# A change to a kernel

A Trainium2 kernel in Tile for eight cores. Each change is traced through the code before it is run; then its result is given, and at the end why.

## The inputs

From the reference program:

~~~python
kernel_name = 'mk_decoder_preln_d1_seqx_r4_36b8fe'
~~~

The reference program's inputs, by name, type and shape, before any split over the cores:

~~~text
x: bfloat16 [32, 256, 256]
ctx_768: bfloat16 [32, 77, 192]
L0_attn_Wq: bfloat16 [64, 256]
L0_attn_Wk: bfloat16 [64, 256]
L0_attn_Wphi: bfloat16 [64]
L0_attn_Wy_w: bfloat16 [256, 256]
L0_attn_Wy_b: bfloat16 [256]
L0_attn_We_w: bfloat16 [256, 64]
L0_attn_We_b: bfloat16 [256]
L0_xattn_Wq: bfloat16 [256, 256]
L0_xattn_bq: bfloat16 [256]
L0_xattn_Wk: bfloat16 [192, 256]
L0_xattn_bk: bfloat16 [256]
L0_xattn_Wv: bfloat16 [192, 256]
L0_xattn_bv: bfloat16 [256]
L0_xattn_Wo: bfloat16 [256, 256]
L0_xattn_bo: bfloat16 [256]
L0_ffn_Wr: bfloat16 [256, 8]
L0_ffn_br: bfloat16 [8]
L0_ffn_W1: bfloat16 [8, 256, 512]
L0_ffn_b1: bfloat16 [8, 512]
L0_ffn_W2: bfloat16 [8, 512, 256]
L0_ffn_b2: bfloat16 [8, 256]
~~~

## The kernel

This version passes the check below.

~~~python
import numpy as np
import ml_dtypes
import concourse.tile as tile
from concourse import mybir
BF = mybir.dt.bfloat16
F32 = mybir.dt.float32
ALU = mybir.AluOpType
AF = mybir.ActivationFunctionType
AX = mybir.AxisListType
CORES = ("core_a", "core_b", "hbm")
NB = 4
C = 256
A = 64
NK = 77
CH = 16
NPOOL = 8
def input_shard_spec():
    return {"x": (CORES, None, None), "ctx_768": (CORES, None, None)}
def _np_consts():
    ident = np.eye(128, dtype=np.float32)
    gm = np.zeros((128, 128), np.float32)
    for g in range(2):
        gm[g * 64:(g + 1) * 64, g::2] = 1.0
    hm = np.zeros((128, 8), np.float32)
    for h in range(8):
        hm[h * 16:(h + 1) * 16, h] = 1.0
    negE = np.zeros((16, 16, NK), np.float32)
    for h in range(16):
        negE[h, h, :] = -1.0
    selE = np.zeros((8, 8, 128), np.float32)
    for e in range(8):
        selE[e, e, :] = 1.0
    iota8 = np.tile(np.arange(8, dtype=np.float32), (128, 1))
    return ident, gm, hm, negE, selE, iota8
def kernel(tc, ins, outs):
    nc = tc.nc
    out = outs[0]
    V, S, G, T, SY = nc.vector, nc.scalar, nc.gpsimd, nc.tensor, nc.sync
    ident_n, gm_n, hm_n, negE_n, selE_n, iota_n = _np_consts()
    b16 = ml_dtypes.bfloat16
    def inl(name, arr, dt=b16):
        return nc.inline_tensor(np.ascontiguousarray(arr.astype(dt)), name=name)
    from contextlib import ExitStack
    with ExitStack() as st:
        E = st.enter_context
        cp = E(tc.sbuf_pool(name="const", bufs=1))
        wk = E(tc.sbuf_pool(name="work", bufs=2))
        zp = E(tc.sbuf_pool(name="zp", bufs=3))
        ep = E(tc.sbuf_pool(name="ep", bufs=4))
        etp = E(tc.sbuf_pool(name="etp", bufs=5))
        w3 = E(tc.sbuf_pool(name="w3", bufs=3))
        hp = E(tc.sbuf_pool(name="hp", bufs=1))
        p_tr = E(tc.psum_pool(name="p_tr", bufs=2))
        p_s = E(tc.psum_pool(name="p_s", bufs=1))
        p_a = E(tc.psum_pool(name="p_a", bufs=1))
        p_b = E(tc.psum_pool(name="p_b", bufs=1))
        p_y = E(tc.psum_pool(name="p_y", bufs=1))
        p_big = E(tc.psum_pool(name="p_big", bufs=2))
        def small(shape, dt, name, pool=None):
            return (pool or p_a).tile(shape, dt, name=name, tag="m")
        def cload(name, arr, shape, dt=BF, ndt=b16, eng=None):
            t = cp.tile(list(shape), dt, name=name)
            d = inl(name + "_d", arr, ndt)
            (eng or SY).dma_start(out=t[:], in_=d[:])
            return t
        ident = cload("ident", ident_n, (128, 128))
        identf = cload("identf", ident_n, (128, 128), F32, np.float32)
        xb = []
        for b in range(NB):
            t = cp.tile([128, 2, C], BF, name=f"xb{b}")
            SY.dma_start(out=t[:], in_=ins["x"][b].rearrange("(t p) c -> p t c", p=128))
            xb.append(t)
        wqk = cp.tile([128, C], BF, name="wqk")
        SY.dma_start(out=wqk[0:64, :], in_=ins["L0_attn_Wq"][:, :])
        SY.dma_start(out=wqk[64:128, :], in_=ins["L0_attn_Wk"][:, :])
        wy = cp.tile([128, 2, C], BF, name="wy")
        SY.dma_start(out=wy[:], in_=ins["L0_attn_Wy_w"][:, :].rearrange("(t p) c -> p t c", p=128))
        we = cp.tile([128, 2, 2, A], BF, name="we")
        for g in range(2):
            SY.dma_start(out=we[:, :, g, :], in_=ins["L0_attn_We_w"][:, :].rearrange("(t p) a -> p t a", p=128))
        wsel = cp.tile([128, 32], BF, name="wsel")
        V.memset(wsel[:], 0.0)
        SY.dma_start(out=wsel[0:64, 0:1], in_=ins["L0_attn_Wphi"][:].rearrange("(a o) -> a o", o=1))
        SY.dma_start(out=wsel[64:128, 1:2], in_=ins["L0_attn_Wphi"][:].rearrange("(a o) -> a o", o=1))
        yb = cp.tile([2, C], BF, name="yb")
        SY.dma_start(out=yb[0:1, :], in_=ins["L0_attn_Wy_b"][:].rearrange("(o c) -> o c", o=1))
        SY.dma_start(out=yb[1:2, :], in_=ins["L0_attn_We_b"][:].rearrange("(o c) -> o c", o=1))
        gm = cload("gm", gm_n, (128, 128))
        hm = cload("hm", hm_n, (128, 8))
        negE = cload("negE", negE_n, (16, 16, NK))
        selE = cload("selE", selE_n, (8, 8, 128))
        iota8 = cload("iota8", iota_n, (128, 8), F32, np.float32)
        xwq = cp.tile([128, 2, C], BF, name="xwq")
        SY.dma_start(out=xwq[:], in_=ins["L0_xattn_Wq"][:, :].rearrange("(t p) c -> p t c", p=128))
        xwk = cp.tile([96, 2, C], BF, name="xwk")
        SY.dma_start(out=xwk[:], in_=ins["L0_xattn_Wk"][:, :].rearrange("(t p) c -> p t c", p=96))
        xwv = cp.tile([96, 2, C], BF, name="xwv")
        SY.dma_start(out=xwv[:], in_=ins["L0_xattn_Wv"][:, :].rearrange("(t p) c -> p t c", p=96))
        xwo = cp.tile([128, 2, C], BF, name="xwo")
        SY.dma_start(out=xwo[:], in_=ins["L0_xattn_Wo"][:, :].rearrange("(t p) c -> p t c", p=128))
        cols = cp.tile([128, 3, 2], BF, name="cols")
        for k, nm in enumerate(("L0_xattn_bq", "L0_xattn_bk", "L0_xattn_bv")):
            for t_ in range(2):
                SY.dma_start(out=cols[:, k, t_:t_ + 1], in_=ins[nm][t_ * 128:(t_ + 1) * 128].rearrange("(p o) -> p o", o=1))
        bo = cp.tile([1, C], BF, name="bo")
        SY.dma_start(out=bo[:], in_=ins["L0_xattn_bo"][:].rearrange("(o c) -> o c", o=1))
        ctx = cp.tile([NK, NB, 192], BF, name="ctx")
        SY.dma_start(out=ctx[:], in_=ins["ctx_768"][:, :, :].rearrange("b k d -> k b d"))
        wr = cp.tile([128, 2, 8], BF, name="wr")
        SY.dma_start(out=wr[:], in_=ins["L0_ffn_Wr"][:, :].rearrange("(t p) e -> p t e", p=128))
        brr = cp.tile([1, 8], BF, name="brr")
        SY.dma_start(out=brr[:], in_=ins["L0_ffn_br"][:].rearrange("(o c) -> o c", o=1))
        b2 = cp.tile([8, C], BF, name="b2")
        SY.dma_start(out=b2[:], in_=ins["L0_ffn_b2"][:, :])
        w1 = cp.tile([128, 8, 2, 512], BF, name="w1")
        w2 = cp.tile([128, 8, 4, C], BF, name="w2")
        ones_row = cp.tile([2, 128], BF, name="ones_row")
        V.memset(ones_row[:], 1.0)
        cneg = cp.tile([128, 128], BF, name="cneg")
        V.memset(cneg[:], -0.5e-4)
        epsq = cp.tile([128, 1], F32, name="epsq")
        V.memset(epsq[:], 1e-8)
        epsln = cp.tile([128, 2], F32, name="epsln")
        V.memset(epsln[:], 1e-5)
        mhalf = cp.tile([128, 2], F32, name="mhalf")
        V.memset(mhalf[:], -0.5)
        mone = cp.tile([128, 1], F32, name="mone")
        V.memset(mone[:], -1.0)
        wqT = cp.tile([128, 2, 2, A], BF, name="wqT")
        wkT = cp.tile([128, 2, 2, A], BF, name="wkT")
        for cc in range(2):
            ps = small([128, 128], BF, "ps_w")
            T.transpose(ps[:], wqk[:, cc * 128:(cc + 1) * 128], ident[:])
            for g in range(2):
                V.tensor_copy(wqT[:, cc, g, :], ps[:, 0:64])
                V.tensor_copy(wkT[:, cc, g, :], ps[:, 64:128])
        wyT = cp.tile([128, 2, C], BF, name="wyT")
        for dt_ in range(2):
            for cc in range(2):
                ps = small([128, 128], BF, "ps_w")
                T.transpose(ps[:], wy[:, dt_, cc * 128:(cc + 1) * 128], ident[:])
                V.tensor_copy(wyT[:, cc, dt_ * 128:(dt_ + 1) * 128], ps[:])
        weT = cp.tile([128, C], BF, name="weT")
        for ct in range(2):
            ps = small([128, 128], BF, "ps_w")
            T.transpose(ps[:], we[:, ct].rearrange("p g a -> p (g a)"), ident[:])
            V.tensor_copy(weT[:, ct * 128:(ct + 1) * 128], ps[:])
        ball = cp.tile([128, C], F32, name="ball")
        ps = small([128, C], F32, "ps_w")
        T.matmul(ps[:], lhsT=cneg[:], rhs=weT[:], start=True, stop=False)
        T.matmul(ps[:], lhsT=ones_row[0:2, 0:128], rhs=yb[:], start=False, stop=True)
        V.tensor_copy(ball[:], ps[:])
        colsf = cp.tile([128, 3, 2], F32, name="colsf")
        V.tensor_copy(colsf[:], cols[:])
        bqs = cp.tile([128, 2], F32, name="bqs")
        V.tensor_scalar(out=bqs[:], in0=cols[:, 0, :], scalar1=0.25, scalar2=None, op0=ALU.mult)
        bo2 = cp.tile([1, C], BF, name="bo2")
        ps = small([1, C], F32, "ps_w")
        for cc in range(2):
            T.matmul(ps[:], lhsT=cols[:, 2, cc:cc + 1], rhs=xwo[:, cc, :], start=(cc == 0), stop=False)
        T.matmul(ps[:], lhsT=ones_row[0:1, 0:1], rhs=bo[:], start=False, stop=True)
        V.tensor_copy(bo2[:], ps[:])
        def layernorm(src, dst, nm):
            st_ = wk.tile([128, 6], F32, name=f"st{nm}", tag="ln_st")
            mv = wk.tile([128, 2], F32, name=f"mv{nm}", tag="ln_mv")
            rs = wk.tile([128, 1], F32, name=f"rs{nm}", tag="ln_rs")
            mr = wk.tile([128, 1], F32, name=f"mr{nm}", tag="ln_mr")
            V.bn_stats(out=st_[:], in_=src)
            V.bn_aggr(out=mv[:], in_=st_[:])
            G.tensor_tensor(out=rs[:], in0=mv[:, 1:2], in1=epsln[:, 0:1], op=ALU.add)
            G.tensor_tensor(out=rs[:], in0=rs[:], in1=mhalf[:, 0:1], op=ALU.pow)
            G.tensor_tensor(out=mr[:], in0=mv[:, 0:1], in1=rs[:], op=ALU.mult)
            G.tensor_tensor(out=mr[:], in0=mr[:], in1=mone[:], op=ALU.mult)
            G.tensor_scalar(out=dst, in0=src, scalar1=rs[:, 0:1], scalar2=mr[:, 0:1], op0=ALU.mult, op1=ALU.add)
        def transp(src, pool=None):
            ps = small([128, 2, 128], BF, "ps_t", pool)
            for cc in range(2):
                T.transpose(ps[:, cc, :], src[:, cc * 128:(cc + 1) * 128], ident[:])
            return ps
        kbd = {}
        vaug = {}
        qkv = {}
        x1s = {}
        sTs = {}
        eTs = {}
        every = [nc.dram_tensor(f"every{n}", [8, 128, C], BF) for n in range(2 * NB)]
        def stage_w(e):
            SY.dma_start(out=w1[:, e], in_=ins["L0_ffn_W1"][e].rearrange("(t p) f -> p t f", p=128))
            SY.dma_start(out=w2[:, e], in_=ins["L0_ffn_W2"][e].rearrange("(t p) c -> p t c", p=128))
            r = wk.tile([128, 512], BF, name="w1row", tag="w1row")
            SY.dma_start(out=r[:], in_=ins["L0_ffn_W1"][e, 255:256, :].to_broadcast([128, 512]))
            yield
            yield
            V.tensor_tensor(out=w1[:, e], in0=w1[:, e], in1=r[:, None, :].to_broadcast([128, 2, 512]), op=ALU.subtract)
            SY.dma_start(out=w1[127:128, e, 1, :], in_=ins["L0_ffn_b1"][e:e + 1, :])
            yield
        def stage_kv(b):
            ps = small([96, 2, NK + 1], BF, "ps_c", p_y)
            for t_ in range(2):
                T.transpose(ps[:, t_, 0:NK], ctx[:, b, t_ * 96:(t_ + 1) * 96], ident[0:NK, 0:NK])
            yield
            cT = wk.tile([96, 2, NK], BF, name="cT")
            V.tensor_copy(cT[:], ps[:, :, 0:NK])
            kT = wk.tile([128, 2, NK], BF, name="kT")
            ps_ = small([128, 2 * NK + C], F32, "ps_k", p_y)
            ps = ps_[:, 0:2 * NK].rearrange("p (h k) -> p h k", k=NK)
            for hh in range(2):
                for t_ in range(2):
                    T.matmul(ps[:, hh, :], lhsT=xwk[:, t_, hh * 128:(hh + 1) * 128], rhs=cT[:, t_, :], start=(t_ == 0), stop=(t_ == 1))
            psv = ps_[0:NK, 2 * NK:2 * NK + C]
            for t_ in range(2):
                T.matmul(psv, lhsT=cT[:, t_, :], rhs=xwv[:, t_, :], start=(t_ == 0), stop=(t_ == 1))
            yield
            for hh in range(2):
                V.tensor_scalar(out=kT[:, hh, :], in0=ps[:, hh, :], scalar1=colsf[:, 1, hh:hh + 1], scalar2=None, op0=ALU.add)
            va = wk.tile([NK, 16, 17], BF, name="va")
            V.memset(va[:, :, 16:17], 1.0)
            V.tensor_copy(va[:, :, 0:16], psv.rearrange("k (h d) -> k h d", d=16))
            vaug[b] = va
            yield
            kb = wk.tile([128, 2, 8, NK], BF, name="kbd")
            for hh in range(2):
                G.tensor_tensor(out=kb[:, hh], in0=kT[:, hh, None, :].to_broadcast([128, 8, NK]),
                                in1=hm[:, :, None].to_broadcast([128, 8, NK]), op=ALU.mult)
                yield
            kbd[b] = kb
        def stage_a(b):
            xT = wk.tile([128, 2, 2, 128], BF, name="xT1")
            xns = []
            for t_ in range(2):
                xn = wk.tile([128, C], BF, name="xn1")
                layernorm(xb[b][:, t_, :], xn[:], "1")
                xns.append(xn)
            yield
            yield
            for t_ in range(2):
                ps = transp(xns[t_], p_y)
                yield
                V.tensor_copy(xT[:, :, t_, :], ps[:])
            xf = xT[:].rearrange("p c t n -> p c (t n)")
            psqk = small([128, 2, C], F32, "ps_q", p_y)
            psq, psk = psqk[:, 0, :], psqk[:, 1, :]
            for cc in range(2):
                T.matmul(psq, lhsT=wqT[:, cc].rearrange("p g a -> p (g a)"), rhs=xf[:, cc, :], start=(cc == 0), stop=(cc == 1))
            for cc in range(2):
                T.matmul(psk, lhsT=wkT[:, cc].rearrange("p g a -> p (g a)"), rhs=xf[:, cc, :], start=(cc == 0), stop=(cc == 1))
            yield
            qf = wk.tile([128, 128], F32, name="qf")
            kk = wk.tile([128, C], BF, name="kk")
            V.tensor_copy(kk[:], psk)
            for g in range(2):
                V.tensor_copy(qf[g * 64:(g + 1) * 64, :], psq[g * 64:(g + 1) * 64, :].rearrange("p (i g) -> p i g", g=2)[:, :, g])
            vy = w3.tile([128, 2, C], BF, name="vy")
            qkv[b] = (qf, kk, vy)
            ps = small([128, 2, C], F32, "ps_vy", p_y)
            for jt in range(2):
                for cc in range(2):
                    T.matmul(ps[:, jt, :], lhsT=xf[:, cc, jt * 128:(jt + 1) * 128], rhs=wyT[:, cc, :], start=(cc == 0), stop=(cc == 1))
            yield
            V.tensor_tensor(out=vy[:], in0=ps[:], in1=ball[:, None, :].to_broadcast([128, 2, C]), op=ALU.add)
        NU = 2 * NB
        NCK = 64 // CH
        zs, es = {}, {}
        def make_z(c):
            n, ck = divmod(c, NCK)
            b, u = divmod(n, 2)
            qf, kk, _ = qkv[b]
            p0 = u * 64 + ck * CH
            z = zp.tile([128, CH, C], BF, name="z")
            zs[c] = z
            nd = (CH - NPOOL) // 4
            for st_ in range(4):
                if st_ * 4 < NPOOL:
                    h = st_ * 4
                    G.tensor_tensor(out=z[:, h:h + 4, :], in0=kk[:, None, :].to_broadcast([128, 4, C]),
                                    in1=qf[:, p0 + h:p0 + h + 4, None].to_broadcast([128, 4, C]), op=ALU.add)
                for h in range(NPOOL + st_ * nd, NPOOL + (st_ + 1) * nd):
                    V.tensor_scalar(out=z[:, h, :], in0=kk[:], scalar1=qf[:, p0 + h:p0 + h + 1], scalar2=0.0, op0=ALU.add, op1=ALU.max)
                if st_ == 3:
                    V.tensor_scalar(out=z[:, 0:NPOOL, :], in0=z[:, 0:NPOOL, :], scalar1=0.0, scalar2=None, op0=ALU.max)
                yield
        def sqrt(c):
            z = zs.pop(c)
            e = ep.tile([128, CH, 2, 128], BF, name="e")
            es[c] = e
            S.activation(e[:].rearrange("p a b c -> p (a b c)"), z[:].rearrange("p a b -> p (a b)"), AF.Sqrt, bias=epsq[:, 0:1])
        def el_pe(n, k):
            if k == 0:
                sTs[n] = p_s.tile([128, 2, 160], F32, name="sT")
                eTs[n] = []
            ck, g4 = divmod(k, CH // 4)
            if g4 == 0:
                eTs[n].append(etp.tile([128, CH, 2, 128], BF, name="eT"))
            e, eT, sT = es[n * NCK + ck], eTs[n][ck], sTs[n]
            tr = p_tr.tile([128, 4, 2, 128], BF, name="tr")
            for kk_ in range(4):
                h = g4 * 4 + kk_
                pl = ck * CH + h
                for jh in range(2):
                    T.transpose(tr[:, kk_, jh, :], e[:, h, jh, :], ident[:])
                    T.matmul(sT[:, jh, 2 * pl:2 * pl + 32], lhsT=e[:, h, jh, :], rhs=wsel[:], start=True, stop=True)
            def evac(on_act=False):
                dst = eT[:, g4 * 4:g4 * 4 + 4].rearrange("p a b c -> p (a b c)")
                src = tr[:].rearrange("p a b c -> p (a b c)")
                V.tensor_copy(dst, src)
            return evac
        def stage_sm(n):
            b, u = divmod(n, 2)
            sS = wk.tile([128, 2, 128], F32, name="sS")
            V.tensor_copy(sS[:], sTs[n][:, :, 0:128])
            sI = small([128, 2, 128], F32, "sI")
            for jh in range(2):
                T.transpose(sI[:, jh, :], sS[:, jh, :], identf[:])
            yield
            nm = wk.tile([128, 1], F32, name="nm")
            V.tensor_reduce(out=nm[:], in_=sI[:].rearrange("p a b -> p (a b)"), axis=AX.X, op=ALU.max, negate=True)
            ex = wk.tile([128, 2, 128], BF, name="ex")
            den = wk.tile([128, 1], F32, name="den")
            S.activation(ex[:].rearrange("p a b -> p (a b)"), sI[:].rearrange("p a b -> p (a b)"), AF.Exp, bias=nm[:, 0:1], accum_out=den[:])
            yield "exp"
            rden = wk.tile([128, 1], F32, name="rden")
            V.tensor_scalar(out=rden[:], in0=den[:], scalar1=1e-9, scalar2=None, op0=ALU.add)
            V.reciprocal(out=rden[:], in_=rden[:])
            xTp = small([128, 2, 128], BF, "xTp")
            for jh in range(2):
                T.transpose(xTp[:, jh, :], ex[:, jh, :], ident[:])
            yield
            exT = wk.tile([128, 2, 160], BF, name="exT")
            V.memset(exT[:, :, 128:160], 0.0)
            V.tensor_copy(exT[:, :, 0:128], xTp[:])
            pe = small([128, 160], F32, "pe")
            for pl in range(64):
                for jh in range(2):
                    T.matmul(pe[:, 2 * pl:2 * pl + 32], lhsT=eTs[n][pl // CH][:, pl % CH, jh, :], rhs=exT[:, jh, 2 * pl:2 * pl + 32], start=(jh == 0), stop=(jh == 1))
                if pl % 16 == 15:
                    yield
            vy = qkv[b][2]
            E2 = wk.tile([128, 128], BF, name="E2")
            V.tensor_tensor(out=E2[:], in0=pe[:, 0:128], in1=gm[:], op=ALU.mult)
            ps = small([128, C], F32, "ps_o")
            for jh in range(2):
                T.matmul(ps[:], lhsT=exT[:, jh, 0:128], rhs=vy[:, jh, :], start=(jh == 0), stop=False)
            T.matmul(ps[:], lhsT=E2[:], rhs=weT[:], start=False, stop=True)
            yield
            x1 = w3.tile([128, C], F32, name="x1")
            V.scalar_tensor_tensor(out=x1[:], in0=ps[:], scalar=rden[:, 0:1], in1=xb[b][:, u, :], op0=ALU.mult, op1=ALU.add)
            x1s[n] = x1
            xn = wk.tile([128, C], BF, name="xn2")
            layernorm(x1[:], xn[:], "2")
            yield
            yield
            pt = transp(xn)
            yield
            xT = wk.tile([128, 2, 128], BF, name="xT2")
            V.tensor_copy(xT[:], pt[:])
            ps = small([128, 2, 128], F32, "ps_xq")
            for hh in range(2):
                for cc in range(2):
                    T.matmul(ps[:, hh, :], lhsT=xwq[:, cc, hh * 128:(hh + 1) * 128], rhs=xT[:, cc, :], start=(cc == 0), stop=(cc == 1))
            yield
            qT = wk.tile([128, 2, 128], BF, name="qT")
            for hh in range(2):
                V.tensor_scalar(out=qT[:, hh, :], in0=ps[:, hh, :], scalar1=0.25, scalar2=bqs[:, hh:hh + 1], op0=ALU.mult, op1=ALU.add)
            mq = wk.tile([128, 16], BF, name="mq")
            for hh in range(2):
                pss = []
                for h4 in range(2):
                    ps = p_big.tile([128, 4, NK], F32, name="ps_sm", tag="big")
                    T.matmul(ps[:], lhsT=qT[:, hh, :], rhs=kbd[b][:, hh, h4 * 4:h4 * 4 + 4, :], start=True, stop=True)
                    pss.append(ps)
                yield
                for h4 in range(2):
                    V.tensor_reduce(out=mq[:, hh * 8 + h4 * 4:hh * 8 + h4 * 4 + 4], in_=pss[h4][:], axis=AX.X, op=ALU.max)
            ps = small([16, 128], BF, "ps_mt")
            T.transpose(ps[:], mq[:], ident[:])
            yield
            mT = wk.tile([16, 128], BF, name="mT")
            V.tensor_copy(mT[:], ps[:])
            yield "exp"
            PT = hp.tile([NK, 16, 128], BF, name="PT")
            for h4 in range(4):
                ps = p_big.tile([NK, 4, 128], F32, name="ps_sT", tag="big")
                for k in range(4):
                    h = h4 * 4 + k
                    T.matmul(ps[:, k, :], lhsT=kbd[b][:, h // 8, h % 8, :], rhs=qT[:, h // 8, :], start=True, stop=False)
                    T.matmul(ps[:, k, :], lhsT=negE[:, h, :], rhs=mT[:], start=False, stop=True)
                S.activation(PT[:, h4 * 4:h4 * 4 + 4, :], ps[:], AF.Exp)
                yield
            yield "done"
            ps = p_big.tile([128, 16, 17], F32, name="ps_av", tag="big")
            for h in range(16):
                T.matmul(ps[:, h, :], lhsT=PT[:, h, :], rhs=vaug[b][:, h, :], start=True, stop=True)
            yield
            rd = wk.tile([128, 16], F32, name="rd")
            V.reciprocal(out=rd[:], in_=ps[:, :, 16])
            at = wk.tile([128, C], BF, name="at")
            V.tensor_tensor(out=at[:].rearrange("p (h d) -> p h d", d=16), in0=ps[:, :, 0:16],
                            in1=rd[:, :, None].to_broadcast([128, 16, 16]), op=ALU.mult)
            pt = transp(at, p_b)
            yield
            aT = wk.tile([128, 2, 128], BF, name="aT")
            V.tensor_copy(aT[:], pt[:])
            ps = small([128, C], F32, "ps_wo", p_b)
            for cc in range(2):
                T.matmul(ps[:], lhsT=aT[:, cc, :], rhs=xwo[:, cc, :], start=(cc == 0), stop=False)
            T.matmul(ps[:], lhsT=ones_row[0:1, 0:128], rhs=bo2[:], start=False, stop=True)
            yield
            x2 = w3.tile([128, C], F32, name="x2")
            V.tensor_tensor(out=x2[:], in0=ps[:], in1=x1[:], op=ALU.add)
            xn = wk.tile([128, C], BF, name="xn3")
            layernorm(x2[:], xn[:], "3")
            yield
            yield
            pt = transp(xn, p_b)
            yield
            xT = wk.tile([128, 2, 128], BF, name="xT3")
            V.tensor_copy(xT[:], pt[:])
            V.memset(xn[:, 255:256], 1.0)
            ps = small([128, 8], F32, "ps_r", p_b)
            for cc in range(2):
                T.matmul(ps[:], lhsT=xT[:, cc, :], rhs=wr[:, cc, :], start=(cc == 0), stop=False)
            T.matmul(ps[:], lhsT=ones_row[0:1, 0:128], rhs=brr[:], start=False, stop=True)
            yield
            lg = wk.tile([128, 8], F32, name="lg")
            V.tensor_copy(lg[:], ps[:])
            m8 = wk.tile([128, 8], F32, name="m8")
            i8 = wk.tile([128, 8], mybir.dt.uint32, name="i8")
            V.max_with_indices(out_max=m8[:], out_indices=i8[:], in_=lg[:])
            nm = wk.tile([128, 1], F32, name="rnm")
            V.tensor_scalar(out=nm[:], in0=m8[:, 0:1], scalar1=-1.0, scalar2=None, op0=ALU.mult)
            ifl = wk.tile([128, 1], F32, name="ifl")
            V.tensor_copy(ifl[:], i8[:, 0:1])
            oh = wk.tile([128, 8], BF, name="oh")
            V.tensor_scalar(out=oh[:], in0=iota8[:], scalar1=ifl[:, 0:1], scalar2=None, op0=ALU.is_equal)
            pt = small([128, 2, 128], BF, "ps_t3", p_b)
            T.transpose(pt[0:8, 0, :], oh[:], ident[:])
            T.transpose(pt[:, 1, :], xn[:, 128:256], ident[:])
            yield
            oneT = wk.tile([8, 128], BF, name="oneT")
            V.tensor_copy(oneT[:], pt[0:8, 0, :])
            V.tensor_copy(xT[:, 1, :], pt[:, 1, :])
            mb = hp.tile([128, 8, 128], BF, name="mb")
            xm = hp.tile([128, 8, 2, 128], BF, name="xm")
            pms = []
            for e4 in range(2):
                pm = p_big.tile([128, 4, 128], F32, name="ps_mb", tag="big")
                for k in range(4):
                    T.matmul(pm[:, k, :], lhsT=selE[:, e4 * 4 + k, :], rhs=oneT[:], start=True, stop=True)
                pms.append(pm)
            yield
            for e4 in range(2):
                V.tensor_copy(mb[:, e4 * 4:e4 * 4 + 4, :], pms[e4][:])
                yield
            for e in range(8):
                G.tensor_tensor(out=xm[:, e], in0=xT[:], in1=mb[:, e, None, :].to_broadcast([128, 2, 128]), op=ALU.mult)
                if e % 4 == 3:
                    yield
            yield "gelu"
            hT = hp.tile([128, 8, 4, 128], BF, name="hT")
            for e in range(8):
                ph = p_big.tile([128, 4, 128], F32, name="ph", tag="big")
                for ft in range(4):
                    for cc in range(2):
                        T.matmul(ph[:, ft, :], lhsT=w1[:, e, cc, ft * 128:(ft + 1) * 128], rhs=xm[:, e, cc, :], start=(cc == 0), stop=(cc == 1))
                S.activation(hT[:, e], ph[:], AF.Gelu)
                yield
            yield "done"
            pr = wk.tile([128, 8], F32, name="pr")
            sm = wk.tile([128, 1], F32, name="sm")
            S.activation(pr[:], lg[:], AF.Exp, bias=nm[:, 0:1], accum_out=sm[:])
            yield "done"
            wgt = wk.tile([128, 1], F32, name="wgt")
            V.reciprocal(out=wgt[:], in_=sm[:])
            y = small([128, C], F32, "y", p_y)
            T.matmul(y[:], lhsT=oneT[:], rhs=b2[:], start=True, stop=False)
            for e in range(8):
                for ft in range(4):
                    T.matmul(y[:], lhsT=hT[:, e, ft, :], rhs=w2[:, e, ft, :], start=False, stop=(e == 7 and ft == 3))
                if e % 2:
                    yield
            ob = wk.tile([128, C], BF, name="ob")
            V.scalar_tensor_tensor(out=ob[:], in0=y[:], scalar=wgt[:, 0:1], in1=x2[:], op0=ALU.mult, op1=ALU.add)
            ev = every[n]
            with tc.collective(replica_groups=[list(range(8))], shared_outs=[ev[:]], sems=1) as cc:
                (recv,) = cc.sems
                inc = cc.remote_dma_broadcast_einops(ev[:], ob[:], remote_sem=recv, repeat="R p f -> S R p f")
                cc.wait_inc(recv, inc, acquire=[ev[:]])
            ov = out[:, :, :].rearrange("(r b) (t p) c -> b t r p c", b=NB, p=128)
            SY.dma_start(out=ov[b, u], in_=ev[:])
            yield
        def go(g):
            for r in g:
                yield
                if r is not None:
                    return
        def chain(*gs):
            for g in gs:
                yield from g
        def take(it, k=1):
            for _ in range(k):
                next(it, None)
        def drain(it):
            for _ in it:
                pass
        E_ = mybir.EngineType
        with tc.manual_schedule(engines={E_.Activation, E_.DVE, E_.PE, E_.Pool}):
            drain(stage_a(0))
            for c in range(2):
                drain(make_z(c))
                sqrt(c)
            for c in (2, 3):
                drain(make_z(c))
            units = {}
            for n in range(NU + 3):
                bg = []
                if n - 1 in units:
                    bg.append((go(units[n - 1]), 14))
                if n - 2 in units:
                    bg.append((go(units[n - 2]), 15))
                q = []
                if n - 3 in units:
                    q.append(go(units[n - 3]))
                if n % 2 == 0 and n < NU:
                    q.append(stage_kv(n // 2))
                    if n // 2 + 1 < NB:
                        q.append(stage_a(n // 2 + 1))
                bg.append((chain(*q), 18))
                if n < 2:
                    bg.append((chain(*[stage_w(e) for e in range(n * 4, n * 4 + 4)]), 12))
                zg = None
                if n + 1 < NU:
                    zg = chain(make_z(4 * n + 4), make_z(4 * n + 5))
                ev = None
                cnt = [0] * len(bg)
                for k in range(16):
                    if n < NU:
                        if k == 0:
                            sqrt(4 * n + 2)
                            sqrt(4 * n + 3)
                        e2 = el_pe(n, k)
                    for i, (g, m) in enumerate(bg):
                        want = -(-(k + 1) * m // 16)
                        take(g, want - cnt[i])
                        cnt[i] = want
                    if zg is not None:
                        take(zg, 1 if k < 8 else 0)
                        if k == 6:
                            sqrt(4 * n + 4)
                        if k == 10:
                            sqrt(4 * n + 5)
                    if ev:
                        ev()
                    ev = e2 if n < NU else None
                if ev:
                    ev()
                for g, _ in bg:
                    drain(g)
                zg = iter(())
                if n + 1 < NU:
                    zg = chain(make_z(4 * n + 6), make_z(4 * n + 7))
                if n < NU:
                    units[n] = stage_sm(n)
                    take(units[n])
                if n - 2 in units:
                    for _ in go(units[n - 2]):
                        take(zg)
                if n - 1 in units:
                    for _ in go(units[n - 1]):
                        take(zg)
                if n - 2 in units:
                    drain(go(units[n - 2]))
                if n < NU:
                    drain(go(units[n]))
                drain(zg)
~~~

## The check

Each version is built for the chip and then run in the instruction-level simulator with its race detector on. The run must end, and the outputs must be finite and agree with the reference within bounds. A version can fail by a data race, a semaphore race, a deadlock, NaN or inf, wrong values, a read of memory that it has not written, or a refusal by the build. The simulator fills memory that was never written with NaN and refuses most reads of bytes that still belong to an earlier tile. Tile gives a tile its slot at its first write; tiles of one tag take their slots in the order in which the code first writes them, while other ready work may be reordered; a deadlock over slots is found when the kernel is built.

## Change 1, to the kernel above

~~~diff
--- before.py
+++ after.py
@@ -13,6 +13,8 @@
 A = 64
 NK = 77
 CH = 16
+WP = 64
+NCL = 5
 NPOOL = 8
 def input_shard_spec():
     return {"x": (CORES, None, None), "ctx_768": (CORES, None, None)}
@@ -24,10 +26,10 @@
     hm = np.zeros((128, 8), np.float32)
     for h in range(8):
         hm[h * 16:(h + 1) * 16, h] = 1.0
-    negE = np.zeros((16, 16, NK), np.float32)
+    negE = np.zeros((128, 16, NK), np.float32)
     for h in range(16):
         negE[h, h, :] = -1.0
-    selE = np.zeros((8, 8, 128), np.float32)
+    selE = np.zeros((128, 8, 128), np.float32)
     for e in range(8):
         selE[e, e, :] = 1.0
     iota8 = np.tile(np.arange(8, dtype=np.float32), (128, 1))
@@ -78,7 +80,7 @@
         we = cp.tile([128, 2, 2, A], BF, name="we")
         for g in range(2):
             SY.dma_start(out=we[:, :, g, :], in_=ins["L0_attn_We_w"][:, :].rearrange("(t p) a -> p t a", p=128))
-        wsel = cp.tile([128, 32], BF, name="wsel")
+        wsel = cp.tile([128, WP], BF, name="wsel")
         V.memset(wsel[:], 0.0)
         SY.dma_start(out=wsel[0:64, 0:1], in_=ins["L0_attn_Wphi"][:].rearrange("(a o) -> a o", o=1))
         SY.dma_start(out=wsel[64:128, 1:2], in_=ins["L0_attn_Wphi"][:].rearrange("(a o) -> a o", o=1))
@@ -87,8 +89,8 @@
         SY.dma_start(out=yb[1:2, :], in_=ins["L0_attn_We_b"][:].rearrange("(o c) -> o c", o=1))
         gm = cload("gm", gm_n, (128, 128))
         hm = cload("hm", hm_n, (128, 8))
-        negE = cload("negE", negE_n, (16, 16, NK))
-        selE = cload("selE", selE_n, (8, 8, 128))
+        negE = cload("negE", negE_n, (128, 16, NK))
+        selE = cload("selE", selE_n, (128, 8, 128))
         iota8 = cload("iota8", iota_n, (128, 8), F32, np.float32)
         xwq = cp.tile([128, 2, C], BF, name="xwq")
         SY.dma_start(out=xwq[:], in_=ins["L0_xattn_Wq"][:, :].rearrange("(t p) c -> p t c", p=128))
@@ -108,10 +110,11 @@
         SY.dma_start(out=ctx[:], in_=ins["ctx_768"][:, :, :].rearrange("b k d -> k b d"))
         wr = cp.tile([128, 2, 8], BF, name="wr")
         SY.dma_start(out=wr[:], in_=ins["L0_ffn_Wr"][:, :].rearrange("(t p) e -> p t e", p=128))
-        brr = cp.tile([1, 8], BF, name="brr")
-        SY.dma_start(out=brr[:], in_=ins["L0_ffn_br"][:].rearrange("(o c) -> o c", o=1))
-        b2 = cp.tile([8, C], BF, name="b2")
-        SY.dma_start(out=b2[:], in_=ins["L0_ffn_b2"][:, :])
+        brr = cp.tile([128, 8], BF, name="brr")
+        SY.dma_start(out=brr[:], in_=ins["L0_ffn_br"][:].rearrange("(o c) -> o c", o=1).to_broadcast([128, 8]))
+        b2 = cp.tile([128, C], BF, name="b2")
+        V.memset(b2[:], 0.0)
+        SY.dma_start(out=b2[0:8, :], in_=ins["L0_ffn_b2"][:, :])
         w1 = cp.tile([128, 8, 2, 512], BF, name="w1")
         w2 = cp.tile([128, 8, 4, C], BF, name="w2")
         ones_row = cp.tile([2, 128], BF, name="ones_row")
@@ -154,12 +157,22 @@
         V.tensor_copy(colsf[:], cols[:])
         bqs = cp.tile([128, 2], F32, name="bqs")
         V.tensor_scalar(out=bqs[:], in0=cols[:, 0, :], scalar1=0.25, scalar2=None, op0=ALU.mult)
-        bo2 = cp.tile([1, C], BF, name="bo2")
+        bo2 = cp.tile([128, C], BF, name="bo2")
+        V.memset(bo2[:], 0.0)
+        one0 = cp.tile([128, 128], BF, name="one0")
+        V.memset(one0[:], 0.0)
+        V.memset(one0[0:1, :], 1.0)
+        mqs, ohs = [], []
+        for k in range(2):
+            mqs.append(cp.tile([128, 128], BF, name=f"mq{k}"))
+            V.memset(mqs[k][:], 0.0)
+            ohs.append(cp.tile([128, 128], BF, name=f"oh{k}"))
+            V.memset(ohs[k][:], 0.0)
         ps = small([1, C], F32, "ps_w")
         for cc in range(2):
             T.matmul(ps[:], lhsT=cols[:, 2, cc:cc + 1], rhs=xwo[:, cc, :], start=(cc == 0), stop=False)
         T.matmul(ps[:], lhsT=ones_row[0:1, 0:1], rhs=bo[:], start=False, stop=True)
-        V.tensor_copy(bo2[:], ps[:])
+        V.tensor_copy(bo2[0:1, :], ps[:])
         def layernorm(src, dst, nm):
             st_ = wk.tile([128, 6], F32, name=f"st{nm}", tag="ln_st")
             mv = wk.tile([128, 2], F32, name=f"mv{nm}", tag="ln_mv")
@@ -250,7 +263,7 @@
             V.tensor_copy(kk[:], psk)
             for g in range(2):
                 V.tensor_copy(qf[g * 64:(g + 1) * 64, :], psq[g * 64:(g + 1) * 64, :].rearrange("p (i g) -> p i g", g=2)[:, :, g])
-            vy = w3.tile([128, 2, C], BF, name="vy")
+            vy = wk.tile([128, 2, C], BF, name="vy")
             qkv[b] = (qf, kk, vy)
             ps = small([128, 2, C], F32, "ps_vy", p_y)
             for jt in range(2):
@@ -286,7 +299,7 @@
             S.activation(e[:].rearrange("p a b c -> p (a b c)"), z[:].rearrange("p a b -> p (a b)"), AF.Sqrt, bias=epsq[:, 0:1])
         def el_pe(n, k):
             if k == 0:
-                sTs[n] = p_s.tile([128, 2, 160], F32, name="sT")
+                sTs[n] = p_s.tile([128, 2, 128 + WP], F32, name="sT")
                 eTs[n] = []
             ck, g4 = divmod(k, CH // 4)
             if g4 == 0:
@@ -298,12 +311,21 @@
                 pl = ck * CH + h
                 for jh in range(2):
                     T.transpose(tr[:, kk_, jh, :], e[:, h, jh, :], ident[:])
-                    T.matmul(sT[:, jh, 2 * pl:2 * pl + 32], lhsT=e[:, h, jh, :], rhs=wsel[:], start=True, stop=True)
-            def evac(on_act=False):
-                dst = eT[:, g4 * 4:g4 * 4 + 4].rearrange("p a b c -> p (a b c)")
-                src = tr[:].rearrange("p a b c -> p (a b c)")
-                V.tensor_copy(dst, src)
+                    T.matmul(sT[:, jh, 2 * pl:2 * pl + WP], lhsT=e[:, h, jh, :], rhs=wsel[:], start=True, stop=True)
+            def evac():
+                V.tensor_copy(eT[:, g4 * 4:g4 * 4 + 4].rearrange("p a b c -> p (a b c)"), tr[:].rearrange("p a b c -> p (a b c)"))
             return evac
+        def el(n):
+            ev = None
+            for k in range(16):
+                e2 = el_pe(n, k)
+                if ev:
+                    ev()
+                ev = e2
+                if k < 15:
+                    yield
+            ev()
+            yield
         def stage_sm(n):
             b, u = divmod(n, 2)
             sS = wk.tile([128, 2, 128], F32, name="sS")
@@ -325,13 +347,13 @@
             for jh in range(2):
                 T.transpose(xTp[:, jh, :], ex[:, jh, :], ident[:])
             yield
-            exT = wk.tile([128, 2, 160], BF, name="exT")
-            V.memset(exT[:, :, 128:160], 0.0)
+            exT = wk.tile([128, 2, 128 + WP], BF, name="exT")
+            V.memset(exT[:, :, 128:128 + WP], 0.0)
             V.tensor_copy(exT[:, :, 0:128], xTp[:])
-            pe = small([128, 160], F32, "pe")
+            pe = small([128, 128 + WP], F32, "pe")
             for pl in range(64):
                 for jh in range(2):
-                    T.matmul(pe[:, 2 * pl:2 * pl + 32], lhsT=eTs[n][pl // CH][:, pl % CH, jh, :], rhs=exT[:, jh, 2 * pl:2 * pl + 32], start=(jh == 0), stop=(jh == 1))
+                    T.matmul(pe[:, 2 * pl:2 * pl + WP], lhsT=eTs[n][pl // CH][:, pl % CH, jh, :], rhs=exT[:, jh, 2 * pl:2 * pl + WP], start=(jh == 0), stop=(jh == 1))
                 if pl % 16 == 15:
                     yield
             vy = qkv[b][2]
@@ -361,7 +383,7 @@
             qT = wk.tile([128, 2, 128], BF, name="qT")
             for hh in range(2):
                 V.tensor_scalar(out=qT[:, hh, :], in0=ps[:, hh, :], scalar1=0.25, scalar2=bqs[:, hh:hh + 1], op0=ALU.mult, op1=ALU.add)
-            mq = wk.tile([128, 16], BF, name="mq")
+            mq = mqs[n % 2]
             for hh in range(2):
                 pss = []
                 for h4 in range(2):
@@ -371,10 +393,10 @@
                 yield
                 for h4 in range(2):
                     V.tensor_reduce(out=mq[:, hh * 8 + h4 * 4:hh * 8 + h4 * 4 + 4], in_=pss[h4][:], axis=AX.X, op=ALU.max)
-            ps = small([16, 128], BF, "ps_mt")
+            ps = small([128, 128], BF, "ps_mt")
             T.transpose(ps[:], mq[:], ident[:])
             yield
-            mT = wk.tile([16, 128], BF, name="mT")
+            mT = wk.tile([128, 128], BF, name="mT")
             V.tensor_copy(mT[:], ps[:])
             yield "exp"
             PT = hp.tile([NK, 16, 128], BF, name="PT")
@@ -403,7 +425,7 @@
             ps = small([128, C], F32, "ps_wo", p_b)
             for cc in range(2):
                 T.matmul(ps[:], lhsT=aT[:, cc, :], rhs=xwo[:, cc, :], start=(cc == 0), stop=False)
-            T.matmul(ps[:], lhsT=ones_row[0:1, 0:128], rhs=bo2[:], start=False, stop=True)
+            T.matmul(ps[:], lhsT=one0[:], rhs=bo2[:], start=False, stop=True)
             yield
             x2 = w3.tile([128, C], F32, name="x2")
             V.tensor_tensor(out=x2[:], in0=ps[:], in1=x1[:], op=ALU.add)
@@ -418,11 +440,10 @@
             V.memset(xn[:, 255:256], 1.0)
             ps = small([128, 8], F32, "ps_r", p_b)
             for cc in range(2):
-                T.matmul(ps[:], lhsT=xT[:, cc, :], rhs=wr[:, cc, :], start=(cc == 0), stop=False)
-            T.matmul(ps[:], lhsT=ones_row[0:1, 0:128], rhs=brr[:], start=False, stop=True)
+                T.matmul(ps[:], lhsT=xT[:, cc, :], rhs=wr[:, cc, :], start=(cc == 0), stop=(cc == 1))
             yield
             lg = wk.tile([128, 8], F32, name="lg")
-            V.tensor_copy(lg[:], ps[:])
+            V.tensor_tensor(out=lg[:], in0=ps[:], in1=brr[:], op=ALU.add)
             m8 = wk.tile([128, 8], F32, name="m8")
             i8 = wk.tile([128, 8], mybir.dt.uint32, name="i8")
             V.max_with_indices(out_max=m8[:], out_indices=i8[:], in_=lg[:])
@@ -430,14 +451,14 @@
             V.tensor_scalar(out=nm[:], in0=m8[:, 0:1], scalar1=-1.0, scalar2=None, op0=ALU.mult)
             ifl = wk.tile([128, 1], F32, name="ifl")
             V.tensor_copy(ifl[:], i8[:, 0:1])
-            oh = wk.tile([128, 8], BF, name="oh")
-            V.tensor_scalar(out=oh[:], in0=iota8[:], scalar1=ifl[:, 0:1], scalar2=None, op0=ALU.is_equal)
+            oh = ohs[n % 2]
+            V.tensor_scalar(out=oh[:, 0:8], in0=iota8[:], scalar1=ifl[:, 0:1], scalar2=None, op0=ALU.is_equal)
             pt = small([128, 2, 128], BF, "ps_t3", p_b)
-            T.transpose(pt[0:8, 0, :], oh[:], ident[:])
+            T.transpose(pt[:, 0, :], oh[:], ident[:])
             T.transpose(pt[:, 1, :], xn[:, 128:256], ident[:])
             yield
-            oneT = wk.tile([8, 128], BF, name="oneT")
-            V.tensor_copy(oneT[:], pt[0:8, 0, :])
+            oneT = wk.tile([128, 128], BF, name="oneT")
+            V.tensor_copy(oneT[:], pt[:, 0, :])
             V.tensor_copy(xT[:, 1, :], pt[:, 1, :])
             mb = hp.tile([128, 8, 128], BF, name="mb")
             xm = hp.tile([128, 8, 2, 128], BF, name="xm")
@@ -452,7 +473,7 @@
                 V.tensor_copy(mb[:, e4 * 4:e4 * 4 + 4, :], pms[e4][:])
                 yield
             for e in range(8):
-                G.tensor_tensor(out=xm[:, e], in0=xT[:], in1=mb[:, e, None, :].to_broadcast([128, 2, 128]), op=ALU.mult)
+                V.tensor_tensor(out=xm[:, e], in0=xT[:], in1=mb[:, e, None, :].to_broadcast([128, 2, 128]), op=ALU.mult)
                 if e % 4 == 3:
                     yield
             yield "gelu"
@@ -510,7 +531,7 @@
                 sqrt(c)
             for c in (2, 3):
                 drain(make_z(c))
-            units = {}
+            units, els = {}, {0: el(0)}
             for n in range(NU + 3):
                 bg = []
                 if n - 1 in units:
@@ -527,17 +548,18 @@
                 bg.append((chain(*q), 18))
                 if n < 2:
                     bg.append((chain(*[stage_w(e) for e in range(n * 4, n * 4 + 4)]), 12))
+                nel = 16 if n == 0 else 16 - NCL
+                if n < NU:
+                    bg.insert(0, (els[n], nel))
                 zg = None
                 if n + 1 < NU:
                     zg = chain(make_z(4 * n + 4), make_z(4 * n + 5))
-                ev = None
                 cnt = [0] * len(bg)
                 for k in range(16):
                     if n < NU:
                         if k == 0:
                             sqrt(4 * n + 2)
                             sqrt(4 * n + 3)
-                        e2 = el_pe(n, k)
                     for i, (g, m) in enumerate(bg):
                         want = -(-(k + 1) * m // 16)
                         take(g, want - cnt[i])
@@ -548,27 +570,27 @@
                             sqrt(4 * n + 4)
                         if k == 10:
                             sqrt(4 * n + 5)
-                    if ev:
-                        ev()
-                    ev = e2 if n < NU else None
-                if ev:
-                    ev()
                 for g, _ in bg:
                     drain(g)
-                zg = iter(())
+                zg = eg = iter(())
                 if n + 1 < NU:
                     zg = chain(make_z(4 * n + 6), make_z(4 * n + 7))
+                    eg = els[n + 1] = el(n + 1)
                 if n < NU:
                     units[n] = stage_sm(n)
                     take(units[n])
-                if n - 2 in units:
-                    for _ in go(units[n - 2]):
-                        take(zg)
-                if n - 1 in units:
-                    for _ in go(units[n - 1]):
-                        take(zg)
+                steps = 0
+                for w in (n - 2, n - 1):
+                    if w in units:
+                        for _ in go(units[w]):
+                            take(zg)
+                            if steps % 2 and steps < 2 * NCL:
+                                take(eg)
+                            steps += 1
                 if n - 2 in units:
                     drain(go(units[n - 2]))
                 if n < NU:
                     drain(go(units[n]))
                 drain(zg)
+                if n + 1 < NU:
+                    take(eg, NCL - min(steps // 2, NCL))
~~~

### Trace

1. Hunks in order.
- `WP = 64`, `NCL = 5` are new constants.
- `negE_n` and `selE_n` get 128 rows, zero outside their old ones, and both loads follow.
- `wsel` widens to 64 columns.
- `brr` becomes a [128, 8] broadcast load. `b2` becomes [128, C], memset, then DMA into rows 0:8.
- `bo2` becomes [128, C], memset, then row 0 copied. `one0`, `mqs` and `ohs` are new const tiles.
- `vy` moves from `w3` (3 buffers) to `wk` (2).
- `sT`, `exT` and `pe` widen to 192 columns.
- `evac` is rewritten. A generator `el(n)` wraps `el_pe`.
- `mq`, `mT`, `oh`, `oneT` are padded to 128. The `brr` matmul becomes a DVE add. `xm` moves from Pool to DVE.
- The driver puts `els[n]` first in `bg` and runs `NCL` steps of `el(n + 1)` at the end of iteration n.

2. Do the constants get written before they are read? `mqs[k]` and `ohs[k]` are zeroed in full, then columns 0:16 and 0:8 are rewritten per unit. `b2` is zeroed, then rows 0:8 are loaded. `one0` is zeroed with row 0 set to 1, so `one0.T @ bo2` gives row 0 broadcast. The padded rows of `negE`, `selE`, `b2` are zero and the padded rows of `mT`, `oneT` are transposed zeros, so the sums are unchanged and no NaN enters.

3. Is the router still right? `stop=(cc == 1)` ends the group after two matmuls, then `in0=ps[:], in1=brr[:]` takes one PSUM and one SBUF input. The Trainium skill's PSUM page allows VectorE one tensor input from PSUM, so this is legal.

4. Do the 64-wide windows stay in bounds? The last pl is 63: columns 126:190 of 192. `sT` takes 2*192*4 = 1536 B, within a 2 KiB bank; `pe` takes 768 B. For `sT`, columns 2pl and 2pl+1 are written last by pl, because later windows start further right; the values hold. For `pe`, jh=0 overwrites and jh=1 adds in the same window. Columns 0:128 are right after pl = 63.

5. Is there SBUF space? In bytes per partition, with 32 B padding: const 57984; z 3*8192 = 24576; e 32768; eT 5*8192 = 40960; w3 (`x1`, `x2`) 6144; hp 4096+2048+4096+8192 = 18432; work 2*15968 = 31936. The sum is 212800, against about 208 KiB. It fits narrowly, and a sixth `eT` slot would not fit.

6. Does `vy` with two slots block? At n=2, `vy` of batch 2 needs batch 0's slot, whose last readers are unit 1's `ps_o` matmuls. Unit 1 runs as `go(units[1])`, with yields after xTp (1), pe (2 to 5) and ps_o (6), so ps_o is issued on the sixth take, at k=6 at the latest. The queue runs `stage_kv` (5 yields) then `stage_a`, whose `vy` write comes on the 12th take, k=10. Later batches have `go(units[n-3])` ahead as well, so they write later still. This is ordered.

7. Does `el(n + 1)` start too early for `sT` (one slot) or `es`? `take(units[n])` issues the `sS` copy from `sTs[n]` before `eg` moves, so that slot's reader precedes. `sqrt(4 * n + 4)` and `sqrt(4 * n + 5)` come at k=6 and k=10 of iteration n, and five steps use only chunks 0 and 1. Chunks 2 and 3 are made at k=0 of the next iteration before `bg`. These close.

8. How many steps does `eg` take at the end of iteration n? The takes fall on steps 1, 3, 5, 7, 9, and the remainder comes from `NCL - min(steps // 2, NCL)`: always 5. In `el`, take 1 does `el_pe(0)`; take 2 does `el_pe(1)` and evac 0; take 5 does `el_pe(4)` and evac 3. `el_pe(4)` calls `etp.tile` for the second `eT`, but a slot is given only at first write, which is evac 4, on take 6.

9. Do five `eT` slots suffice then? After iteration 0, `eT` 0..3 of unit 0 and `eT` 0 of unit 1 are written: five slots full. The first take of iteration 1 is the question. `bg.insert(0, (els[n], nel))` puts `els[1]` first; nel = 11 and at k=0 want = ceil(11/16) = 1. That take does `el_pe(1, 5)` and evac 4, `V.tensor_copy(eT[...], tr[...])`, the first write of unit 1's second `eT`. It needs a slot of unit 0.

10. Who frees one of unit 0's slots? All four of its tiles are read by the pe matmuls of `stage_sm(0)`, `lhsT=eTs[n][pl // CH][...]`. At the end of iteration 0, `take(units[0])` and `drain(go(units[0]))` stop at `yield "exp"`, before any of these. In iteration 1, `go(units[0])` stands behind `els[1]` in `bg`: its first take does `rden` and xTp, its second does `V.tensor_copy(exT[:, :, 0:128], xTp[:])` and pe for pl 0..15.

11. Does that close a cycle? `tc.manual_schedule(engines={..., E_.DVE, E_.PE, ...})` names DVE, so its instructions are taken to be issued in code order; the Trainium skill's ScalarE/VectorE queues are strict FIFO. On DVE, evac 4 waits for a slot. The slot waits for the pe matmuls over pl 0..15. Those need `exT`, a DVE copy queued behind evac 4. Nothing else frees an `eT` slot. The cycle closes at n=1, k=0, with every later n alike.

12. Did the earlier code avoid it? There evac 4 was called at the end of k=5, after ceil(6*14/16) = 6 takes of `go(units[n - 1])`, so pe over pl 0..15 stood earlier in the queues. The head start of five steps plus first place in `bg` removes that lead.

13. Is the moved `xm` multiply on DVE a further fault? It reads `xT` and `mb`, both written by DVE earlier in code and both in SBUF, starting at partition 0. It is legal.

14. Weighing: values, bounds and space hold, the last narrowly. The slot cycle over `eT` is certain if DVE keeps code order, and it is found at build before anything runs. Any escape would need the scheduler to move `exT` ahead of evac 4, which the manual schedule is read as excluding. The forecast is a deadlock.

Verdict before the run: it deadlocks (chance of passing: 6 in 100).

### Result

The version deadlocked.

~~~text
concourse.bass_interp.DeadlockException: Deadlock detected!
Tile w1row_1250 (needed by I-1251, InstDMACopy from kernel.py::204) is waiting for a slot of tag 'w1row' (without tag= or offset=, a tile's tag is its name) of pool 'work' (bufs=2); all of that tag's slots are held by w1row_1156, w1row_951.
Tile eT_902 (needed by I-942, InstTensorCopy from kernel.py::316) is waiting for a slot of tag 'eT' (without tag= or offset=, a tile's tag is its name) of pool 'etp' (bufs=5); all of that tag's slots are held by eT_380, eT_491, eT_616, eT_715, eT_830.
Tile tr_957 (needed by I-958, InstMatmult from kernel.py::313) is waiting for a slot of tag 'tr' (without tag= or offset=, a tile's tag is its name) of pool 'p_tr' (bufs=2); all of that tag's slots are held by tr_903, tr_925.
If the tiles on a line above must be live at the same time, raise bufs= for their tag or give some of them another tag.
Core 0, ins I-944, InstTensorScalarPtr from kernel.py::344 deadlocked waiting for instruction I-942, InstTensorCopy from kernel.py::316 to start in instruction I-944
Core 0, ins I-945, InstReciprocal from kernel.py::345 deadlocked waiting for instruction I-944, InstTensorScalarPtr from kernel.py::344 to complete in instruction I-945
Core 0, ins I-955, InstTensorScalarPtr from kernel.py::291 deadlocked waiting for instruction I-945, InstReciprocal from kernel.py::345 to start in instruction I-955
Core 0, ins I-956, InstTensorScalarPtr from kernel.py::291 deadlocked waiting for instruction I-955, InstTensorScalarPtr from kernel.py::291 to start in instruction I-956
Core 0, ins I-959, InstMatmult from kernel.py::314 deadlocked waiting for instruction I-958, InstMatmult from kernel.py::313 to start in instruction I-959
Core 0, ins I-960, InstMatmult from kernel.py::313 deadlocked waiting for instruction I-959, InstMatmult from kernel.py::314 to start in instruction I-960
[cut]
~~~

## Trying a fix

Steps 9 to 11 found it: I-942 is evac 4, eT_902 the sixth tile, and I-944 and I-945 are `rden`, queued behind it. A repair can issue `exT` and the first pe matmuls before evac 4; delaying and reordering `els[n]` does so within the space. The message is cut.

~~~diff
--- before.py
+++ after.py
@@ -549,7 +549,7 @@
                 if n < 2:
                     bg.append((chain(*[stage_w(e) for e in range(n * 4, n * 4 + 4)]), 12))
-                nel = 16 if n == 0 else 16 - NCL
+                nel = 16 if n == 0 else 17 - NCL
                 if n < NU:
-                    bg.insert(0, (els[n], nel))
+                    bg.insert(1, (chain(iter([None] * min(n, 1)), els[n]), nel))
                 zg = None
                 if n + 1 < NU:
~~~

From n=1 the first background step of `els[n]` is empty, so evac 4 falls at k=1, behind the second take of `units[n - 1]`, which issues pe 0 to 15. Evac 8 and 12 fall at k=6 and k=12, after their readers. The five-step head start, buffer counts and unit pacing stay. The main risk is a later fault hidden by this early stop, such as another slot. Chance of passing: 87 in 100.

The patched version passed the check.

The run confirms the whole patched version in the simulator; it was not run on a chip. The patch cures the fault for the check: evac 4 now follows the pe matmuls that free its slot. It gives up the `el` step at k=0 from n=1 on, and the first place of `els[n]` in `bg` at every n, n=0 included, where that place was no fault. The empty step and the move to index 1 were tested only together. By the code both are needed: with either alone, evac 4 would still stand ahead of the second take of `units[n - 1]`.

## Why change 1 failed

The rule, from the text of the check and the message: a tile takes its slot at its first write, and under `manual_schedule` DVE keeps code order. A first write must therefore not stand, in its queue, ahead of an instruction on which the freeing of its slot depends. Before the change, six takes of `go(units[n - 1])` at k=5 stood ahead of evac 4, and `exT` with the pe matmuls for pl 0 to 15 was among them.

On a chip. The build stops while the instructions are being ordered, so no program exists and nothing reaches a chip.

The trace in hindsight. Steps 9 to 11 decided it.

Step 6 is false where it says the `vy` write comes on "the 12th take, k=10". ceil(10*18/16) is 12, so it comes at k=9. The `ps_o` matmuls are issued at k=5, since ceil(6*14/16) is 6, so the order still holds.

Step 11 took code order on DVE from the name `manual_schedule`, an inference that the message settles. The sum of 212800 bytes in step 5 recounts exactly. The failing version never reached values and races; the patched version did and passed, with the same buffer counts.

To carry over. When a change moves a tile's first write ahead of other work on an in-order engine queue, count the slots held at that point, and check that whatever frees one does not depend on an instruction queued behind that write.
